# A change to a kernel

A Trainium2 kernel in raw Bass. Each change is traced through the code before it is run; then its result is given, and at the end why.

## The inputs

From the reference program:

~~~python
kernel_name = 'mk_pixart_seq_d2_seqx_r8_73e909'
~~~

The reference program's inputs, by name, type and shape:

~~~text
x: float32 [2, 512, 128]
ctx_1024: float32 [2, 77, 128]
cond_1024: float32 [2, 128]
L0_xcond_ln1_g: float32 [128]
L0_xcond_ln1_b: float32 [128]
L0_xcond_aff1_w: float32 [128, 256]
L0_xcond_aff1_b: float32 [256]
L0_xcond_ln2_g: float32 [128]
L0_xcond_ln2_b: float32 [128]
L0_xcond_aff2_w: float32 [128, 256]
L0_xcond_aff2_b: float32 [256]
L0_xcond_sa_qw: float32 [128, 128]
L0_xcond_sa_qb: float32 [128]
L0_xcond_sa_kw: float32 [128, 128]
L0_xcond_sa_kb: float32 [128]
L0_xcond_sa_vw: float32 [128, 128]
L0_xcond_sa_vb: float32 [128]
L0_xcond_sa_ow: float32 [128, 128]
L0_xcond_sa_ob: float32 [128]
L0_xcond_ca_qw: float32 [128, 128]
L0_xcond_ca_qb: float32 [128]
L0_xcond_ca_kw: float32 [128, 128]
L0_xcond_ca_kb: float32 [128]
L0_xcond_ca_vw: float32 [128, 128]
L0_xcond_ca_vb: float32 [128]
L0_xcond_ca_ow: float32 [128, 128]
L0_xcond_ca_ob: float32 [128]
L0_xcond_ffn_w1: float32 [128, 512]
L0_xcond_ffn_b1: float32 [512]
L0_xcond_ffn_w2: float32 [512, 128]
L0_xcond_ffn_b2: float32 [128]
L1_xcond_ln_gamma: float32 [128]
L1_xcond_ln_beta: float32 [128]
L1_xcond_Wq: float32 [128, 128]
L1_xcond_Wk: float32 [128, 128]
L1_xcond_Wv: float32 [128, 128]
L1_xcond_router_W: float32 [384, 3]
L1_xcond_router_b: float32 [3]
L1_xcond_e_w1: float32 [3, 384, 256]
L1_xcond_e_b1: float32 [3, 256]
L1_xcond_e_w2: float32 [3, 256, 128]
L1_xcond_e_b2: float32 [3, 128]
L1_xcond_gate_w1: float32 [384, 128]
L1_xcond_gate_b1: float32 [128]
L1_xcond_gate_w2: float32 [128, 128]
L1_xcond_gate_b2: float32 [128]
L1_xcond_out_w: float32 [128, 128]
L1_xcond_out_b: float32 [128]
~~~

## The kernel

This version passes the check below. Parts that the changes do not touch are left out, as marked.

~~~python
from contextlib import ExitStack
import concourse.bass as bass
from concourse import mybir
F32 = mybir.dt.float32
BF16 = mybir.dt.bfloat16
ALU = mybir.AluOpType
ACT = mybir.ActivationFunctionType
AX = mybir.AxisListType
B, L, D = 2, 512, 128
H, DH = 16, 8
LC = 77
DFF = 512
P = 128
QT = L // P
E, RH = 3, 256
RC = RH // P
NE = E * RC + 1
NF = DFF // P
EPS = 1e-5
SCALE = 1.0 / (DH ** 0.5)
SCALE1 = D ** -0.5
HEADS = 4
GROUPS = H // HEADS
PARTS = 3
Q_RUNS = [(0, 0, 3), (3, 1, 2), (5, 2, 1)]
K_RUNS = [(5, None, 1), (3, None, 2), (0, None, 3)]
STACK_DMAS = 16 * 3
STRIP_DMAS = 16 * 2
STACK = 6 * DH
STRIP = 64
VECTORS = [("ln1_g", 1), ("ln1_b", 1), ("aff1_b", 2), ("ln2_g", 1), ("ln2_b", 1), ("aff2_b", 2),
           ("sa_qb", 1), ("sa_kb", 1), ("sa_vb", 1), ("sa_ob", 1), ("ca_qb", 1), ("ca_kb", 1),
           ("ca_vb", 1), ("ca_ob", 1), ("ffn_b1", DFF // P), ("ffn_b2", 1), ("ln_gamma", 1),
           ("ln_beta", 1), ("e_b1", E * RC), ("gate_b1", 1), ("e_b2", E),
           ("cond", B)]
EARLY = [("vec", sum(n for _, n in VECTORS)), ("aff1_w", 2 * D), ("sa_qw", D), ("sa_kw", D),
         ("sa_vw", D)]
LATE = [("ctxT", B * LC), ("ca_kw", D), ("ca_vw", D), ("Wk", D), ("WqT", D), ("Wv", D),
        ("sa_ow", D), ("ca_qw", D), ("ca_ow", D), ("aff2_w", 2 * D), ("ffn_w1", DFF),
        ("ffn_w2", DFF), ("router_W", 3 * E), ("e_w1", 3 * E * RH), ("e_w2", E * RC * D),
        ("gate_w1", 3 * D), ("gate_w2", D), ("out_w", D)]
def places(fields):
    at, out = 0, {}
    for name, n in fields:
        out[name] = at
        at += n
    return out, at
VEC_AT, _ = places(VECTORS)
EARLY_AT, EARLY_N = places(EARLY)
LATE_AT, LATE_N = places(LATE)
SELF, CROSS = 0, 1
TWO_ONES = 1 + 0x3F80 / 2 ** 23
EVENTS = (4 * QT, 4)
OPENING = 2
LEAD = 8
BLOCKS = [(kind, k) for k in range(H // 4) for kind in ("q", "k")]
BUILT = H // 4
FIRST = 4
K_SLOTS = (0, 1, 2, 0, 1, 0)
Q_SLOTS = (0, 0, 0, 1, 1, 2)
ROUND = (0, 1, "M", "M", 2, "V", 3, "M", "M")
WITH_V = ROUND.index("V")
RING = GROUPS
HIDDEN_RING = (3, 6)
CHUNKS = (NE - 1,) + tuple(range(NE - 1))
def plan():
    steps = []
    units = [(kind, b, g) for kind in (SELF, CROSS) for b in range(B) for g in range(GROUPS)]
    rounds = [(u, kt) for u in units for kt in range(QT if u[0] == SELF else 1)]
    todo = [(u, e) for u in units for e in range(EVENTS[u[0]])]
    due = {}
    reach = 2 * GROUPS
    def maxima(last_unit):
        if todo and units.index(todo[0][0]) < last_unit:
            u, e = todo.pop(0)
            steps.append(("maxima", u, e))
            if e == EVENTS[u[0]] - 1:
                steps.append(("split",) + u)
    def put(n, place, step):
        due.setdefault((n, place), []).append(step)
    fill = [("turn_in",), ("block", 4), ("block", 5), ("block", 6), ("block", 7), ("early_v", 0)]
    later = [("early_q",), ("early_k",), ("early_v", 1)]
    steps.append(("stack0",))
    maxima(1)
    for n in range(EVENTS[SELF] - 1):
        maxima(1)
        if n % 2 and fill:
            steps.append(fill.pop(0))
    maxima(2)
    maxima(2)
    steps.append(later.pop(0))
    steps.append(("mrows",) + units[0])
    for n in range(LEAD - 2):
        maxima(2)
        if n % 2 == 0 and later:
            steps.append(later.pop(0))
    steps.append(("stack1",))
    put(0, len(ROUND) - 1, ("ctx_k",))
    put(1, len(ROUND) - 1, ("ctx_v",))
    put(1, len(ROUND) - 1, ("stack_x",))
    put(3, 0, ("strips_q1",))
    put(7, 0, ("strips_k1",))
    for n, step in ((3, "small_ln"), (4, "small_hidden"), (7, "small_router")):
        put(n, len(ROUND) - 1, (step,))
    put(11, 0, ("strips_x",))
    for n in range(3):
        put(11 + n, len(ROUND) - 1, ("fold", n))
    for n, (unit, kt) in enumerate(rounds):
        kind, b, g = unit
        at = units.index(unit)
        last = kt == (QT if kind == SELF else 1) - 1
        if unit == (CROSS, 1, 0):
            steps.append(("values",) + rounds[n - 1] + (n - 1,))
            chain = [step for where in sorted(due) for step in due[where] if step[0] != "reach"]
            due.clear()
            gather, natural, normalise, turn, project, residual = chain
            def group_maxima():
                for _ in range(EVENTS[CROSS]):
                    maxima(len(units))
            steps.extend([gather, ("xblock", 0), ("xblock", 1), natural, normalise, ("xblock", 2)])
            group_maxima()
            steps.extend([turn, ("xblock", 3)])
            group_maxima()
            steps.extend([project, residual, ("xblock", 4), ("mrows", CROSS, 1, 0), ("xblock", 5), ("norm", 0, 0)])
            group_maxima()
            steps.extend([("mrows", CROSS, 1, 1), ("xblock", 6), ("xblock", 7), ("norm_back", 0, 0)])
            group_maxima()
            for c in range(NF):
                steps.append(("ffn1", 0, c))
                if c < 2:
                    steps.append(("mrows", CROSS, 1, GROUPS - 2 + c))
            for c in range(NF):
                put(n + c // 2, WITH_V - 1 + 2 * (c % 2), ("ffn2", 0, c))
            put(n + 2, 0, ("norm", 1, 0))
            put(n + 3, len(ROUND) - 1, ("norm_back", 1, 0))
        if kind == SELF and kt == 2 and units[at + 1][0] == SELF:
            put(n, WITH_V + 2, ("mrows",) + units[at + 1])
        if unit == (SELF, 1, GROUPS - 1):
            put(n, WITH_V + 2, ("mrows", CROSS, 0, kt))
        if last and g % 2 == 1:
            r = g // 2
            put(n + 1, WITH_V + 1, ("gather", kind, b, r))
            put(n + 2, 0 if kind == SELF else WITH_V + 1, ("natural", kind, b, r))
            put(n + 2, 1 if kind == SELF else WITH_V + 2, ("normalise", kind, b, r))
            if r == 1:
                put(n + 2, WITH_V + 2, ("turn", kind, b))
                put(n + 3, WITH_V - 1, ("project", kind, b))
                put(n + 3, WITH_V, ("residual", kind, b))
                if kind == SELF:
                    put(n + 3, len(ROUND) - 1, ("queries", b))
                    put(n + 4, 1, ("rests", b))
                    put(n + 5, len(ROUND) - 1, ("reach", (3 + b) * GROUPS))
                    if b == 0:
                        put(n + 7, len(ROUND) - 1, ("strips_q",))
        for place, token in enumerate(ROUND):
            for step in due.pop((n, place), []):
                if step[0] == "reach":
                    reach = step[1]
                else:
                    steps.append(step)
            if token == "M":
                maxima(reach)
            elif token == "V" and n and unit != (CROSS, 1, 0):
                steps.append(("values",) + rounds[n - 1] + (n - 1,))
            elif token == "V":
                pass
            else:
                steps.append(("scores", unit, kt, n, token))
                steps.append(("exps", unit, kt, n, token))
# ... lines 170 to 188 left out
def hidden(b, first, end):
    return [(half, b, c) for c in range(first, end) for half in ("hidden_x", "hidden_ev")]
def counts(steps):
    seen, out = {}, []
    for s in steps:
        k = s[0]
        out.append(seen.get(k, 0))
        seen[k] = out[-1] + 1
    return out
def block_program(nc, x_nat, x_T, early, late, router_b, rows, out):
    steps = plan()
    nth = counts(steps)
    TURNS = {"mrows": "mT_out", "natural": "o_out", "turn": "oT_out", "project": "x_out",
             "queries": "rest_qx", "ctx_k": "kxf_out", "ctx_v": "v1_out", "small_ln": "ln_copied",
             "small_hidden": "hidden_copied", "small_router": "router_copied", "fold": "fold_out"}
    bank_reader, before = [], ("v_out", 2)
# ... lines 205 to 208 left out
        elif st[0] in TURNS:
# ... lines 210 to 220 left out
    ROUNDS = sum(s[0] == "scores" for s in steps) // HEADS
    CROSS_1 = ROUNDS - GROUPS
    split_nth = {s[1:]: nth[i] for i, s in enumerate(steps) if s[0] == "split"}
    mrows_nth = {s[1:]: nth[i] for i, s in enumerate(steps) if s[0] == "mrows"}
    queries_nth = {s[1]: nth[i] for i, s in enumerate(steps) if s[0] == "queries"}
    with ExitStack() as ctx:
        def sb(name, shape, dt=F32):
            return ctx.enter_context(nc.sbuf_tensor(name, shape, dt))
        def psum(name, shape, dt=F32):
            return ctx.enter_context(nc.psum_tensor(name, shape, dt))
        def sem(name):
            return ctx.enter_context(nc.semaphore(name))
# ... lines 233 to 251 left out
        QS = sb("QS", [P, B, H // 2, L], BF16)
        KS = sb("KS", [P, B, H // 2, L], BF16)
        QX = sb("QX", [P, B, H // 2, L], BF16)
        KX = sb("KX", [P, H // 2, B * LC], BF16)
# ... lines 256 to 265 left out
        VS = sb("VS", [P, B * QT, H, 32])
        VX = sb("VX", [LC, B, H, 32])
        PT = sb("PT", [P, 2, HEADS, L])
# ... lines 269 to 272 left out
        U = sb("U", [P, 2, L])
        rden = sb("rden", [P, 2, QT, 8])
        O = sb("O", [P, QT, D])
        OT = sb("OT", [P, L])
        csa = sb("csa", [P, 2])
        kT1 = sb("kT1", [P, B * LC])
        kfold = sb("kfold", [P, B * LC])
        v1 = sb("v1", [LC, B, D])
        hbias = sb("hbias", [P, E * RC + 1, B])
        rbias = sb("rbias", [P, B, E])
        hT = VS[:, :, :, :].rearrange("p (b a) h c -> p b (a h c)", b=B).rearrange("p b (f t) -> p b f t", t=L)
        s1 = sb("s1", [P, B, QT, LC])
        mx1 = sb("mx1", [P, B, QT])
        sum1 = sb("sum1", [P, B, QT])
        rec1 = sb("rec1", [P, B, QT])
        p1T = sb("p1T", [LC, B, L])
        evT = sb("evT", [P, B, L])
        lg = sb("lg", [P, B, QT, E])
        rmx = sb("rmx", [P, B, QT])
        rsum = sb("rsum", [P, B, QT])
        rrec = sb("rrec", [P, B, QT])
        ehf = [w[:, :, :, :].rearrange("p b k t -> p (b k t)").bitcast(F32) for w in (QS, KS)]
        acc = PT[:, 0, 0:2, :]
        gT = PT[:, 0, 2:4, :]
        y = PT[:, 1, 0:2, :]
        S = psum("S", [P, 3, 512])
        ST = psum("ST", [P, 3, 512])
        UP = psum("UP", [P, 512])
        MB = psum("MB", [P, 512])
        MB16 = MB[:, :].bitcast(BF16)
        def bank(b, i):
            n = 4 * b + i
            if n < 4:
                return ST[:, n, :] if n < 3 else S[:, 2, :]
            return [S[:, 0, :], S[:, 1, :], UP[:, :], MB[:, :]][n - 4]
        def block_bank(n):
            if n < FIRST:
                return [ST[:, 2, :], S[:, 2, :], ST[:, 0, :], MB[:, :]][n]
            return [ST[:, 1, :], ST[:, 2, :], ST[:, 0, :]][(n - FIRST) % 3]
        def mlp_bank(b, c):
            return S[:, c % 2, :] if b == 0 else bank(b, c)
        def mlp_out_bank(b):
            return S[:, 0, :] if b == 0 else bank(b, 3)
        def eh(b, c):
            return ehf[b][:, c * L:(c + 1) * L]
        def norm_bank(site, b, i):
            return S[:, i, :] if (site, b) == (1, 0) else bank(b, i)
        def hidden_bank(b, c):
            if b == 0:
                return bank(0, c % HIDDEN_RING[0])
            return [bank(1, 0), bank(1, 1), bank(0, 2), bank(0, 3), bank(0, 0), bank(0, 1)][c % HIDDEN_RING[1]]
        def expert_bank(b, e):
            return [bank(0, 3), bank(0, 1), bank(0, 2)][e] if b == 0 else [bank(1, 3), bank(1, 1), bank(0, 2)][e]
        def gate_bank(b):
            return bank(0, 3) if b == 0 else bank(1, 2)
        scr_q = nc.dram_tensor("scr_q", [B + 1, 6, P, L], BF16, kind="Internal").ap()
        scr_k = nc.dram_tensor("scr_k", [B, 6, P, L], BF16, kind="Internal").ap()
        scr_kx = nc.dram_tensor("scr_kx", [6, P, B * LC], BF16, kind="Internal").ap()
        def ve(name, i=0, n=1):
            at = EARLY_AT["vec"] + VEC_AT[name] + i
            return w_early[:, at:at + n]
        def we(name, i=0, n=D):
            at = EARLY_AT[name] + i * D
            return w_early[:, at:at + n]
        def wl(name, i=0, n=D):
            at = LATE_AT[name] + i * D
            return w_late[:, at:at + n]
        names = """ld_x0 ld_x1 ld_early ld_xT ld_late ld_small ident16_set ident_set consts ones_set vs_set late_set zeros_set
            selq_zero selk_zero selq_set selk_set kones_set
            aff_ready aff_out stats_out rstd_in rstd_out bn_out normed_out normT_ready xnT_out0 xnT_out1
            q_ready k_ready v_ready q1_out k1_out v_out q2_out k2_out rest_q rest_k q3_out k3_out
            block_ready block_act block_dve qf_ready qf_out split1
            stack_q0 stack_k0 strips_0 stack_q1 stack_k1 stack_qx0 stack_kx strips_1 strips_qx0 xblock_ready xblock_act
            ctx_ready ctx_v_ready kxf_out split_x strips_kx vx_out kT1_out v1_out
            ln_ready hidden_ready router_ready ln_copied hidden_copied router_copied
            mod_step mod2_step mod2_out small_out
            s_ready max_out mp1 mp2 mparts mrows_ready mT_out mrows_in0 mrows_in1
            st_ready exp_out u_ready u_out nat_ready rden_out o_out turn_ready oT_out
            proj_ready x_out qx_ready qx1_out qxf_out split_qx rest_qx qx2_out qx3_out
            n_ready n_stats n_aggr n_var n_rstd n_normed nT_ready nT_out0 nT_out1
            f_ready f_out f2_ready x3_out l_s_ready l_max l_sub l_exp l_sum l_rec l_p l_pT l_pT_out
            l_ev l_ev_out r_ready r_lg r_mx r_sub r_exp r_sum r_rec r_p
            fold_ready fold_out x3_nat a0_step a0_out
            e_ready e_out gate_ready gate_sum gate_out expert_ready acc_step acc_out t_out y_out
            stored""".split()
        s = {n: sem(n) for n in names}
        block = ctx.enter_context(nc.Block())
        def stack(eng, scr, dense, runs, done, parts):
            for at, first, times in runs:
                name, n = parts[times - 1 if first is None else first]
                eng.wait_ge(s[name], n)
                if first is None:
                    src = dense[:, 0:times, :]
                else:
                    src = dense[:, first:first + 1, :].to_broadcast([P, times, dense.shape[2]])
                eng.dma_start(scr[at:at + times].rearrange("i p t -> p i t"), src).then_inc(done, 16)
        def strips(eng, dst, scr, done, k0=0):
            for q in range(2):
                src = scr[:, 64 * q:64 * q + 64, :].rearrange("i (d k) t -> i d k t", d=DH)
                eng.dma_start(dst[STRIP * q:STRIP * q + STACK, k0:, :].rearrange("p k t -> p (k t)"),
                              src[:, :, k0:, :].rearrange("i d k t -> i d (k t)")).then_inc(done, 16)
        @block.sync
        def _(sp):
            sp.dma_start(xn[:, 0:QT, :], x_nat[:, 0:QT, :]).then_inc(s["ld_x0"], 16)
            sp.dma_start(w_early[:, :], early).then_inc(s["ld_early"], 16)
            sp.dma_start(xn[:, QT:B * QT, :], x_nat[:, QT:B * QT, :]).then_inc(s["ld_x1"], 16)
            sp.dma_start(w_late[:, :], late).then_inc(s["ld_late"], 16)
            sp.dma_start(xT[:, :, :], x_T).then_inc(s["ld_xT"], 16)
            sp.dma_start(rb_row[:, :], router_b).then_inc(s["ld_small"], 16)
            sp.dma_start(wide_rows[:, :, :], rows).then_inc(s["ld_small"], 16)
            for i, step in enumerate(steps):
                if step[0] == "mrows":
                    kind, b, g = step[1:]
                    n = nth[i]
                    sp.wait_ge(s["mT_out"], n + 1)
                    dst = QS if kind == SELF else QX
                    for q in range(2):
                        row = STRIP * q + STACK
                        sp.dma_start(dst[row:row + PARTS, b, 2 * g:2 * g + 2, :],
                                     mT[2 * PARTS * q:2 * PARTS * (q + 1), n % 2, :]
                                     ).then_inc(s[f"mrows_in{n % 2}"], 16)
                elif step[0] == "stack1":
                    stack(sp, scr_q[1], part1[:, 0, :, :], Q_RUNS, s["stack_q1"], [("split1", x) for x in (1, 3, 4)])
                    stack(sp, scr_k[1], part1[:, 1, :, :], K_RUNS, s["stack_k1"], [("split1", x) for x in (5, 7, 8)])
                elif step[0] == "strips_q1":
                    sp.wait_ge(s["stack_q1"], STACK_DMAS)
                    strips(sp, QS[:, 1, :, :], scr_q[1], s["strips_1"])
                elif step[0] == "strips_k1":
                    sp.wait_ge(s["late_set"], 1)
                    sp.wait_ge(s["stack_k1"], STACK_DMAS)
                    strips(sp, KS[:, 1, :, :], scr_k[1], s["strips_1"])
                elif step[0] == "stack_x":
                    stack(sp, scr_kx, partx[:, :, :], K_RUNS, s["stack_kx"], [("split_x", x) for x in (1, 3, 4)])
                elif step[0] == "strips_x":
                    sp.wait_ge(s["ones_set"], 2)
                    sp.wait_ge(s["stack_kx"], STACK_DMAS)
                    strips(sp, KX[:, :, :], scr_kx, s["strips_kx"])
            for b in range(B):
                for half in range(2):
                    sp.wait_ge(s["y_out"], 2 * b + half + 1)
                    sp.dma_start(out[b, half * L // 2:(half + 1) * L // 2, :].rearrange("(t p) d -> p t d", p=P),
                                 y[:, b, half * L // 2:(half + 1) * L // 2].rearrange("p (t d) -> p t d", d=D)
                                 ).then_inc(s["stored"], 16)
            sp.wait_ge(s["stored"], 2 * 16 * B)
        @block.gpsimd
        def _(pool):
            g = nc.gpsimd
            def select_ones(t, n, sem, pattern):
                pool.wait_ge(s["zeros_set"], n)
                g.affine_select(out=t, in_=t, compare_op=ALU.not_equal, fill=1.0, base=0, pattern=pattern,
                                channel_multiplier=1).then_inc(sem, 1)
            g.memset(ident16[:, :], 0.0).then_inc(s["zeros_set"], 1)
            select_ones(ident16[:, :], 1, s["ident16_set"], [[-1, P]])
            g.memset(selk[:, :, :, :].bitcast(F32), 0.0).then_inc(s["selk_zero"], 1)
            g.memset(ident[:, :], 0.0).then_inc(s["zeros_set"], 1)
            select_ones(ident[:, :], 2, s["ident_set"], [[-1, P]])
            g.memset(half[:, :], -0.5).then_inc(s["zeros_set"], 1)
            def ones_columns(t, sem):
                v = t.rearrange("p a (r s j) c -> p (a r) s j c", s=2, j=HEADS)
                for sl in range(2):
                    g.memset(v[:, :, sl, :, 16 * sl + DH], 1.0).then_inc(sem, 1)
            pool.wait_ge(s["zeros_set"], 3)
            for b in range(B):
                pool.wait_ge(s["rstd_in"], b + 1)
                g.tensor_tensor(rstd[:, b * QT:(b + 1) * QT], rstd[:, b * QT:(b + 1) * QT],
                                half[:, b * QT:(b + 1) * QT], ALU.pow).then_inc(s["rstd_out"], 1)
            g.memset(ones_row[:, :], 1.0).then_inc(s["consts"], 1)
            def parts_of(full, dense, sem, n):
                g.tensor_copy(dense[:, 0, :], full).then_inc(sem, 1)
                pool.wait_ge(sem, n + 1)
                g.tensor_tensor(full, full, dense[:, 0, :], ALU.subtract).then_inc(sem, 1)
                pool.wait_ge(sem, n + 2)
                g.tensor_copy(dense[:, 1, :], full).then_inc(sem, 1)
                pool.wait_ge(sem, n + 3)
                g.tensor_tensor(dense[:, 2, :], full, dense[:, 1, :], ALU.subtract).then_inc(sem, 1)
            for i, step in enumerate(steps):
                if step[0] == "split":
                    n = nth[i]
                    sl = n % RING
                    k, b, grp = step[1:]
                    pool.wait_ge(s["max_out"], event_at[(k, b, grp), EVENTS[k] - 1] + 1)
                    if n >= RING:
                        pool.wait_ge(s["mrows_ready"], n - RING + 1)
                    g.tensor_copy(mpart[:, sl, :, :, 0, :], negm[:, sl, :, :, :]).then_inc(s["mp1"], 1)
                    pool.wait_ge(s["mp1"], 2 * n + 1)
                    g.tensor_tensor(mrest[:, sl, :, :, :], negm[:, sl, :, :, :], mpart[:, sl, :, :, 0, :], ALU.subtract).then_inc(s["mp1"], 1)
                    pool.wait_ge(s["mp1"], 2 * n + 2)
                    g.tensor_copy(mpart[:, sl, :, :, 1, :], mrest[:, sl, :, :, :]).then_inc(s["mp2"], 1)
                    pool.wait_ge(s["mp2"], n + 1)
                    g.tensor_tensor(mpart[:, sl, :, :, 2, :], mrest[:, sl, :, :, :], mpart[:, sl, :, :, 1, :], ALU.subtract).then_inc(s["mparts"], 1)
                elif step[0] == "stack0":
                    stack(g, scr_q[0], part[:, 0, :, :], Q_RUNS, s["stack_q0"], [(x, 1) for x in ("q1_out", "q2_out", "q3_out")])
                    stack(g, scr_k[0], part[:, 1, :, :], K_RUNS, s["stack_k0"], [(x, 1) for x in ("k1_out", "k2_out", "k3_out")])
                    g.memset(KS[:, 0, BUILT:, :].bitcast(F32), TWO_ONES).then_inc(s["ones_set"], 1)
                    g.memset(KX[:, :, :].bitcast(F32), TWO_ONES).then_inc(s["ones_set"], 1)
                    g.memset(VS[:, 0:QT, :, :], 0.0).then_inc(s["vs_set"], 1)
                    pool.wait_ge(s["vs_set"], 1)
                    ones_columns(VS[:, 0:QT, :, :], s["vs_set"])
                    pool.wait_ge(s["ones_set"], 1)
                    pool.wait_ge(s["stack_q0"], STACK_DMAS)
                    strips(g, QS[:, 0, :, :], scr_q[0], s["strips_0"], BUILT)
                    pool.wait_ge(s["stack_k0"], STACK_DMAS)
                    strips(g, KS[:, 0, :, :], scr_k[0], s["strips_0"], BUILT)
                    g.memset(VS[:, QT:, :, :], 0.0).then_inc(s["vs_set"], 1)
                    g.memset(KS[:, 1, :, :].bitcast(F32), TWO_ONES).then_inc(s["late_set"], 1)
                    g.memset(VX[:, :, :, :], 0.0).then_inc(s["late_set"], 1)
                    pool.wait_ge(s["vs_set"], 4)
                    ones_columns(VS[:, QT:, :, :], s["vs_set"])
                    pool.wait_ge(s["late_set"], 2)
                    ones_columns(VX[:, :, :, :], s["late_set"])
                elif step[0] in ("early_q", "early_k"):
                    j = int(step[0] == "early_k")
                    pool.wait_ge(s["qf_out"], j + 1)
                    parts_of(qkf[:, j, :], part1[:, j, :, :], s["split1"], 4 * j)
                elif step == ("queries", 0):
                    pool.wait_ge(s["qxf_out"], 1)
                    parts_of(rest[:, 0, :], part[:, 0, :, :], s["split_qx"], 0)
                    stack(g, scr_q[B], part[:, 0, :, :], Q_RUNS, s["stack_qx0"], [("split_qx", x) for x in (1, 3, 4)])
                elif step[0] == "strips_q":
                    m = mrows_nth[SELF, 1, 2]
                    pool.wait_ge(s[f"mrows_in{m % 2}"], 32 * (m // 2 + 1))
                    pool.wait_ge(s["stack_qx0"], STACK_DMAS)
                    strips(g, QX[:, 0, :, :], scr_q[B], s["strips_qx0"])
                elif step[0] == "ctx_k":
                    pool.wait_ge(s["kxf_out"], 1)
                    parts_of(restx[:, :], partx[:, :, :], s["split_x"], 0)
                elif step[0] == "small_router":
                    pool.wait_ge(s["router_copied"], 1)
                    for j in range(2):
                        last = g.tensor_scalar(aff[:, 1, j, :], smalls[:, B * j:B * j + B], ve("aff2_b", j), None, ALU.add)
                    last.then_inc(s["mod2_step"], 1)
                    pool.wait_ge(s["mod2_step"], 1)
                    g.tensor_scalar(lnA[:, 1, :], aff[:, 1, 0, :], ve("ln2_g"), None, ALU.mult)
                    g.tensor_scalar(lnB[:, 1, :], aff[:, 1, 0, :], ve("ln2_b"), None, ALU.mult).then_inc(s["mod2_step"], 1)
                    pool.wait_ge(s["mod2_step"], 2)
                    g.tensor_tensor(lnB[:, 1, :], lnB[:, 1, :], aff[:, 1, 1, :], ALU.add).then_inc(s["mod2_out"], 1)
                    at = 2 * B
                    g.tensor_tensor(csa[:, 0:1], smalls[:, at:at + 1], ve("sa_ob"), ALU.add)
                    g.tensor_tensor(csa[:, 1:2], smalls[:, at + 1:at + 2], ve("ca_ob"), ALU.add)
                    at += 2
                    for b in range(B):
                        hp = smalls[:, at:at + B * NE].rearrange("p (c b) -> p c b", b=B)
                        g.tensor_tensor(hbias[:, 0:NE - 1, b], hp[:, 0:NE - 1, b], ve("e_b1", 0, NE - 1), ALU.add)
                        g.tensor_tensor(hbias[:, NE - 1:NE, b], hp[:, NE - 1:NE, b], ve("gate_b1"), ALU.add)
                    at += B * NE
                    g.tensor_copy(rbias[:, :, :], smalls[:, at:at + B * E].rearrange("p (b e) -> p b e", b=B)).then_inc(s["small_out"], 1)
                elif step[0] == "norm":
                    b = step[2]
                    pool.wait_ge(s["n_var"], nth[i] + 1)
                    g.tensor_tensor(rstd[:, b * QT:(b + 1) * QT], rstd[:, b * QT:(b + 1) * QT],
                                    half[:, b * QT:(b + 1) * QT], ALU.pow).then_inc(s["n_rstd"], 1)
        @block.tensor
        def _(pe):
            mm = nc.tensor.matmul
            pe.wait_ge(s["ld_early"], 16)
            cond = ve("cond", 0, B)
            for i in range(2):
                last = mm(MB[:, B * i:B * i + B], we("aff1_w", i), cond, start=True, stop=True)
            last.then_inc(s["aff_ready"], 1)
            pe.wait_ge(s["ident16_set"], 1)
            pe.wait_ge(s["ident_set"], 1)
            wide = ident16[:, :].unsqueeze(1).to_broadcast([P, QT, P])
            def warm():
                for _ in range(OPENING):
                    mm(UP[:, :], ident16[:, :], wide, start=True, stop=True)
            warm()
            def turn_in(b, dst):
                for t in range(QT):
                    pe.wait_ge(s["normed_out"], b * QT + t + 1)
                    last = nc.tensor.transpose(dst[:, t * P:(t + 1) * P], normed[:, b * QT + t, :], ident[:, :])
                last.then_inc(s["normT_ready"], 1)
            def project_v(b, dst):
                for t in range(QT):
                    last = mm(dst[:, t * P:(t + 1) * P], xnT[:, b, t * P:(t + 1) * P], we("sa_vw"), start=True, stop=True)
                last.then_inc(s["v_ready"], 1)
            turn_in(0, ST[:, 0, :])
            warm()
            pe.wait_ge(s["xnT_out0"], 1)
            mm(S[:, 0, :], we("sa_qw"), xnT[:, 0, :], start=True, stop=True).then_inc(s["q_ready"], 1)
            mm(S[:, 1, :], we("sa_kw"), xnT[:, 0, :], start=True, stop=True).then_inc(s["k_ready"], 1)
            def block_part(n, p):
                kind, k = BLOCKS[n]
                sel, j = (selq, 0) if kind == "q" else (selk, 1)
                return mm(block_bank(n), sel[:, p, k, :], part[:, j, p, :], start=(p == 0), stop=(p == PARTS - 1))
            pe.wait_ge(s["selq_set"], 6)
            pe.wait_ge(s["selk_set"], 6)
            pe.wait_ge(s["mod_step"], 1)
            for p, (qs, ks) in enumerate((("q1_out", "k1_out"), ("q2_out", "k2_out"), ("q3_out", "k3_out"))):
                for j, done in enumerate((qs, ks)):
                    pe.wait_ge(s[done], 1)
                    for n in range(j, FIRST, 2):
                        last = block_part(n, p)
                        if p == PARTS - 1:
                            last.then_inc(s["block_ready"], 1)
            def maxima(unit, e):
                kind, b, g = unit
                n = event_at[unit, e]
                if n < 3:
                    pe.wait_ge(*((s["rest_q"], 1), (s["rest_k"], 1), (s["block_dve"], 1))[n])
                if kind == SELF and b == 0 and g >= GROUPS // 2:
                    pe.wait_ge(s["strips_0"], 2 * STRIP_DMAS)
                elif kind == SELF and b == 0:
                    pe.wait_ge(s["block_dve"], 1)
                    pe.wait_ge(s["block_act"], 4 * g + 2 * (e // 2 % 2) + 1)
                elif kind == SELF:
                    pe.wait_ge(s["strips_1"], 2 * STRIP_DMAS)
                elif b == 0:
                    pe.wait_ge(s["strips_qx0"], STRIP_DMAS)
                    pe.wait_ge(s["strips_kx"], STRIP_DMAS)
                else:
                    pe.wait_ge(s["xblock_act"], g + 1)
                    pe.wait_ge(s["max_out"], event_at["xblock", 2 * g + 1] + 1)
                if n >= 3:
                    pe.wait_ge(s["max_out"], n - 2)
                p = e % 2
                r = slice(STRIP * p, STRIP * p + STACK)
                if kind == SELF:
                    i, jj = e // 4, e // 2 % 2
                    last = mm(S[:, n % 3, :], QS[r, b, 2 * g + jj, i * P:(i + 1) * P],
                              KS[r, b, 2 * g + jj, :], start=True, stop=True)
                else:
                    for t in range(2):
                        for jj in range(2):
                            q0 = (2 * (e // 2) + t) * P
                            last = mm(S[:, n % 3, (2 * t + jj) * LC:(2 * t + jj + 1) * LC],
                                      QX[r, b, 2 * g + jj, q0:q0 + P], KX[r, 2 * g + jj, b * LC:(b + 1) * LC],
                                      start=True, stop=True)
                last.then_inc(s["s_ready"], 1)
            def scores(unit, kt, n, j):
                kind, b, g = unit
                if n == 0:
                    pe.wait_ge(s["block_act"], len(BLOCKS) - 1)
                if n == CROSS_1:
                    pe.wait_ge(s["xblock_act"], GROUPS)
                m = mrows_nth[unit]
                pe.wait_ge(s[f"mrows_in{m % 2}"], 32 * (m // 2 + 1))
                k = HEADS * n + j
                if k >= 3:
                    pe.wait_ge(s["exp_out"], k - 2)
                r = slice(STRIP * (j % 2), STRIP * (j % 2) + STACK + PARTS)
                block = 2 * g + j // 2
                if kind == SELF:
                    mm(ST[:, k % 3, :], KS[r, b, block, kt * P:(kt + 1) * P], QS[r, b, block, :],
                       start=True, stop=True).then_inc(s["st_ready"], 1)
                else:
                    mm(ST[0:LC, k % 3, :], KX[r, block, b * LC:(b + 1) * LC], QX[r, b, block, :],
                       start=True, stop=True).then_inc(s["st_ready"], 1)
            def values(unit, kt, n):
                kind, b, g = unit
                nk = QT if kind == SELF else 1
                first = g % 2 == 0 and kt == 0
                final = g % 2 == 1 and kt == nk - 1
                w = (kind * B + b) * 2 + g // 2
                if first:
                    if w:
                        pe.wait_ge(s["u_out"], w)
                    else:
                        pe.wait_ge(s["v_out"], 2 * B)
                    if kind == CROSS:
                        pe.wait_ge(s["vx_out"], 2)
                        if b == 1:
                            pe.wait_ge(s["xblock_act"], GROUPS)
                pe.wait_ge(s["exp_out"], HEADS * (n + 1))
                for j in range(HEADS):
                    h = HEADS * g + j
                    if kind == SELF:
                        last = mm(UP[32 * j:32 * j + 32, :], VS[:, b * QT + kt, h, :], PT[:, n % 2, j, :],
                                  start=first, stop=final)
                    else:
                        last = mm(UP[32 * j:32 * j + 32, :], VX[:, b, h, :], PT[0:LC, n % 2, j, :],
                                  start=first, stop=final)
                last.then_inc(s["u_ready"], 1)
            for i, step in enumerate(steps):
                kind = step[0]
                if kind in TURNS:
# ... lines 648 to 663 left out
                elif kind == "xblock":
                    k = step[1]
                    if k % 2:
                        n = event_at[step]
                        pe.wait_ge(s["max_out"], n - 2)
                        dst, done = S[:, n % 3, :], "s_ready"
                    else:
                        dst, done = (ST[:, 2, :], UP[:, :])[k // 2 % 2], "xblock_ready"
                        if k == 0:
                            pe.wait_ge(s["exp_out"], HEADS * CROSS_1)
                        elif k == 2:
                            pe.wait_ge(s["u_out"], 3 * B)
                        else:
                            pe.wait_ge(s["xblock_act"], k // 2 - 1)
                    for p, out in enumerate(("qx1_out", "qx2_out", "qx3_out")):
                        if k == 0:
                            pe.wait_ge(s[out], 1)
                        last = mm(dst, selq[:, p, k, :], part[:, 0, p, :], start=(p == 0), stop=(p == PARTS - 1))
                    last.then_inc(s[done], 1)
                elif kind == "turn_in":
                    turn_in(1, UP[:, :])
# ... lines 685 to 855 left out
        def _(act):
            a = nc.scalar.activation
            def first_part(ps, bias, dense, out_sem):
                a(dense, ps, ACT.Identity, bias=bias).then_inc(out_sem, 1)
# ... lines 860 to 867 left out
            def values_out(b, ps):
                act.wait_ge(s["v_ready"], b + 1)
                act.wait_ge(s["vs_set"], 3 * b + 3)
                dst = VS[:, b * QT:(b + 1) * QT, :, :].rearrange("p a (r s j) c -> p (a r) s j c", s=2, j=HEADS)
                src = ps.rearrange("p (ar s j d) -> p ar s j d", s=2, j=HEADS, d=DH)
                for sl in range(2):
                    nc.scalar.copy(dst[:, :, sl, :, 16 * sl:16 * sl + DH], src[:, :, sl, :, :]).then_inc(s["v_out"], 1)
            act.wait_ge(s["q_ready"], 1)
            first_part(S[:, 0, :], ve("sa_qb"), part[:, 0, 0, :], s["q1_out"])
# ... lines 877 to 882 left out
            def block_out(n, ready):
                kind, k = BLOCKS[n]
                act.wait_ge(s["block_ready"], ready)
                if kind == "q":
                    a(QS[:, 0, k, :], block_bank(n), ACT.Identity).then_inc(s["block_act"], 1)
                else:
                    a(KS[:, 0, k, :], block_bank(n), ACT.Identity, bias=kones[:, :]).then_inc(s["block_act"], 1)
            block_out(0, 1)
            block_out(2, 2)
            act.wait_ge(s["kones_set"], 1)
            block_out(3, 4)
            for i, step in enumerate(steps):
# ... lines 895 to 905 left out
                elif kind == "xblock" and step[1] % 2 == 0:
                    k = step[1]
                    act.wait_ge(s["xblock_ready"], k // 2 + 1)
                    nc.scalar.copy(QX[:, 1, k, :], ST[:, 2, :] if k // 2 % 2 == 0 else UP[:, :]).then_inc(s["xblock_act"], 1)
                elif kind == "turn_in":
                    act.wait_ge(s["normT_ready"], 2)
# ... lines 912 to 923 left out
                elif kind == "ctx_v":
                    act.wait_ge(s["ctx_v_ready"], 1)
                    act.wait_ge(s["late_set"], 4)
                    dst = VX[:, :, :, :].rearrange("p a (r s j) c -> p (a r) s j c", s=2, j=HEADS)
                    src = MB[0:LC, 0:B * D].rearrange("p (ar s j d) -> p ar s j d", s=2, j=HEADS, d=DH)
                    for sl in range(2):
                        nc.scalar.copy(dst[:, :, sl, :, 16 * sl:16 * sl + DH], src[:, :, sl, :, :]).then_inc(s["vx_out"], 1)
                    nc.scalar.copy(v1[:, :, :], MB[0:LC, B * D:2 * B * D].rearrange("p (b d) -> p b d", b=B)).then_inc(s["v1_out"], 1)
                elif kind == "small_ln":
# ... lines 933 to 959 left out
                elif kind == "queries":
# ... lines 961 to 964 left out
                    else:
                        act.wait_ge(s["stack_qx0"], STACK_DMAS)
                        first_part(MB[:, :], ve("ca_qb"), part[:, 0, 0, :], s["qx1_out"])
                elif kind == "norm_back":
# ... lines 969 to 1014 left out
        def _(dve):
# ... lines 1016 to 1019 left out
            for slot, p in enumerate(Q_SLOTS):
                v.tensor_copy(slot_of(selq, p, slot), dense_columns(ident16)).then_inc(s["selq_set"], 1)
            v.tensor_reduce(kones[:, :], ident16[:, :].rearrange("p (q c) -> p q c", q=2)[:, :, STACK:STACK + PARTS],
                            AX.XY, ALU.add).then_inc(s["kones_set"], 1)
            def moments_in(b):
                dve.wait_ge(s[f"ld_x{b}"], 16)
                for t in range(b * QT, (b + 1) * QT):
                    v.bn_stats(stats[:, t, :], xn[:, t, :]).then_inc(s["bn_out"], 1)
                for t in range(b * QT, (b + 1) * QT):
                    dve.wait_ge(s["bn_out"], t + 1)
                    last = v.bn_aggr(mv[:, t, :], stats[:, t, :])
                last.then_inc(s["stats_out"], 1)
                dve.wait_ge(s["stats_out"], b + 1)
                v.tensor_scalar(rstd[:, b * QT:(b + 1) * QT], mv[:, b * QT:(b + 1) * QT, 1], EPS, None, ALU.add).then_inc(s["rstd_in"], 1)
            def normalise_in(b):
                dve.wait_ge(s["rstd_out"], b + 1)
                for t in range(b * QT, (b + 1) * QT):
                    v.tensor_scalar(normed[:, t, :], xn[:, t, :], mv[:, t, 0:1], rstd[:, t:t + 1],
                                    ALU.subtract, ALU.mult).then_inc(s["normed_out"], 1)
# ... lines 1039 to 1043 left out
            def later_parts(ps, bias, dense, rem, n, outs):
                first, r, second, third = [s[x] for x in outs]
                dve.wait_ge(first, n)
                v.scalar_tensor_tensor(rem, ps, bias, dense[:, 0, :], ALU.add, ALU.subtract).then_inc(r, 1)
                dve.wait_ge(r, n)
                v.tensor_copy(dense[:, 1, :], rem).then_inc(second, 1)
                dve.wait_ge(second, n)
                v.tensor_tensor(dense[:, 2, :], rem, dense[:, 1, :], ALU.subtract).then_inc(third, 1)
# ... lines 1052 to 1060 left out
            dve.wait_ge(s["kones_set"], 1)
            v.tensor_scalar(KS[:, 0, 0, :], block_bank(1), kones[:, :], None, ALU.add).then_inc(s["block_dve"], 1)
            for i, step in enumerate(steps):
                kind = step[0]
# ... lines 1065 to 1077 left out
                elif kind == "xblock" and step[1] % 2:
                    n = event_at[step]
                    dve.wait_ge(s["s_ready"], n + 1)
                    v.tensor_copy(QX[:, 1, step[1], :], S[:, n % 3, :]).then_inc(s["max_out"], 1)
                elif kind == "normalise":
                    n = nth[i]
# ... lines 1084 to 1120 left out
                elif kind == "norm_back":
# ... lines 1122 to 1125 left out
                    for t in range(QT):
                        k = b * QT + t
                        src = xn[:, k, :] if site else norm_bank(site, b, 0)[:, t * P:(t + 1) * P]
                        last = v.tensor_scalar(normed[:, k, :], src, mv[:, k, 0:1],
                                               rstd[:, k:k + 1], ALU.subtract, ALU.mult)
                    last.then_inc(s["n_normed"], 1)
# ... lines 1132 to 1208 left out
def e_w1(wl, c, part):
    if c == E * RC:
        return wl("gate_w1", part)
    return wl("e_w1", (part * E + c // RC) * RC + c % RC)
def router_w(w_late, part):
    at = LATE_AT["router_W"] + part * E
    return w_late[:, at:at + E]
def slot_of(sel, p, slot):
    return sel[:, p, :, :].rearrange("p k (q c) -> p k q c", q=2)[:, :, :, slot * DH:(slot + 1) * DH]
def dense_columns(ident16):
    return ident16[:, :].rearrange("p (q d k) -> p k q d", q=2, d=DH)
def last_round(steps, gather):
    _, kind, b, r = gather
    return max(s[3] for s in steps if s[0] == "values" and s[1] == (kind, b, 2 * r + 1))
def modulation(dve, v, s, aff, lnA, lnB, ps, ve, site, bias, g, bb, out_sem):
    for i in range(2):
        last = v.tensor_scalar(aff[:, site, i, :], ps[:, B * i:B * i + B], ve(bias, i), None, ALU.add)
    last.then_inc(s["mod_step"], 1)
    dve.wait_ge(s["mod_step"], 2 * site + 1)
    v.tensor_scalar(lnA[:, site, :], aff[:, site, 0, :], ve(g), None, ALU.mult)
    v.tensor_scalar(lnB[:, site, :], aff[:, site, 0, :], ve(bb), None, ALU.mult).then_inc(s["mod_step"], 1)
    dve.wait_ge(s["mod_step"], 2 * site + 2)
    v.tensor_tensor(lnB[:, site, :], lnB[:, site, :], aff[:, site, 1, :], ALU.add).then_inc(out_sem, 1)
def kernel(**inputs):
# ... lines 1233 to 1237 left out
    for k in ("sa_q", "sa_k", "ca_q", "ca_k"):
        a[k + "w"], a[k + "b"] = a[k + "w"][:, dense], a[k + "b"][dense]
    order = np.array([8 * q + 2 * g + jj for g in range(GROUPS) for jj in range(2) for q in range(2)])
    order = (order[:, None] * DH + np.arange(DH)).reshape(-1)
    for k in ("sa", "ca"):
        a[k + "_vw"], a[k + "_vb"], a[k + "_ow"] = a[k + "_vw"][:, order], a[k + "_vb"][order], a[k + "_ow"][order]
    def wide(w):
        n = w.shape[0] // P
        return w.reshape(n, P, -1).transpose(1, 0, 2).reshape(P, -1)
# ... lines 1247 to 1261 left out
    args = [nc.dram_tensor(k, v.shape, mybir.dt.from_np(v.dtype), kind="ExternalInput").ap() for k, v in feeds.items()]
    out = nc.dram_tensor("out_T", (B, L, D), F32, kind="ExternalOutput").ap()
# ... lines 1264 to 1267 left out
~~~

## The check

Each version is built for the chip and then run in the instruction-level simulator with its race detector on. The run must end, and the outputs must be finite and agree with the reference within bounds. A version can fail by a data race, a semaphore race, a deadlock, NaN or inf, wrong values, a read of memory that it has not written, or a refusal by the build. The simulator fills memory that was never written with NaN and refuses most reads of bytes that still belong to an earlier tile.

## Change 1, to the kernel above

~~~diff
--- before.py
+++ after.py
@@ -98,8 +98,8 @@
     put(0, len(ROUND) - 1, ("ctx_k",))
     put(1, len(ROUND) - 1, ("ctx_v",))
     put(1, len(ROUND) - 1, ("stack_x",))
-    put(3, 0, ("strips_q1",))
-    put(7, 0, ("strips_k1",))
+    put(3, 0, ("strips1", 0))
+    put(7, 0, ("strips1", 1))
     for n, step in ((3, "small_ln"), (4, "small_hidden"), (7, "small_router")):
         put(n, len(ROUND) - 1, (step,))
     put(11, 0, ("strips_x",))
@@ -342,7 +342,7 @@
             aff_ready aff_out stats_out rstd_in rstd_out bn_out normed_out normT_ready xnT_out0 xnT_out1
             q_ready k_ready v_ready q1_out k1_out v_out q2_out k2_out rest_q rest_k q3_out k3_out
             block_ready block_act block_dve qf_ready qf_out split1
-            stack_q0 stack_k0 strips_0 stack_q1 stack_k1 stack_qx0 stack_kx strips_1 strips_qx0 xblock_ready xblock_act
+            stack_q0 stack_k0 strips_0 stack_q1 stack_k1 stack_qx0 stack_kx strips_1_0 strips_1_1 strips_qx0_0 strips_qx0_1 xblock_ready xblock_act
             ctx_ready ctx_v_ready kxf_out split_x strips_kx vx_out kT1_out v1_out
             ln_ready hidden_ready router_ready ln_copied hidden_copied router_copied
             mod_step mod2_step mod2_out small_out
@@ -366,11 +366,11 @@
                 else:
                     src = dense[:, first:first + 1, :].to_broadcast([P, times, dense.shape[2]])
                 eng.dma_start(scr[at:at + times].rearrange("i p t -> p i t"), src).then_inc(done, 16)
-        def strips(eng, dst, scr, done, k0=0):
+        def strips(eng, dst, scr, done, k0=0, k1=H // 2):
             for q in range(2):
                 src = scr[:, 64 * q:64 * q + 64, :].rearrange("i (d k) t -> i d k t", d=DH)
-                eng.dma_start(dst[STRIP * q:STRIP * q + STACK, k0:, :].rearrange("p k t -> p (k t)"),
-                              src[:, :, k0:, :].rearrange("i d k t -> i d (k t)")).then_inc(done, 16)
+                eng.dma_start(dst[STRIP * q:STRIP * q + STACK, k0:k1, :].rearrange("p k t -> p (k t)"),
+                              src[:, :, k0:k1, :].rearrange("i d k t -> i d (k t)")).then_inc(done, 16)
         @block.sync
         def _(sp):
             sp.dma_start(xn[:, 0:QT, :], x_nat[:, 0:QT, :]).then_inc(s["ld_x0"], 16)
@@ -394,13 +394,13 @@
                 elif step[0] == "stack1":
                     stack(sp, scr_q[1], part1[:, 0, :, :], Q_RUNS, s["stack_q1"], [("split1", x) for x in (1, 3, 4)])
                     stack(sp, scr_k[1], part1[:, 1, :, :], K_RUNS, s["stack_k1"], [("split1", x) for x in (5, 7, 8)])
-                elif step[0] == "strips_q1":
+                elif step[0] == "strips1":
+                    k = step[1] * GROUPS
                     sp.wait_ge(s["stack_q1"], STACK_DMAS)
-                    strips(sp, QS[:, 1, :, :], scr_q[1], s["strips_1"])
-                elif step[0] == "strips_k1":
+                    strips(sp, QS[:, 1, :, :], scr_q[1], s[f"strips_1_{step[1]}"], k, k + GROUPS)
                     sp.wait_ge(s["late_set"], 1)
                     sp.wait_ge(s["stack_k1"], STACK_DMAS)
-                    strips(sp, KS[:, 1, :, :], scr_k[1], s["strips_1"])
+                    strips(sp, KS[:, 1, :, :], scr_k[1], s[f"strips_1_{step[1]}"], k, k + GROUPS)
                 elif step[0] == "stack_x":
                     stack(sp, scr_kx, partx[:, :, :], K_RUNS, s["stack_kx"], [("split_x", x) for x in (1, 3, 4)])
                 elif step[0] == "strips_x":
@@ -492,7 +492,8 @@
                     m = mrows_nth[SELF, 1, 2]
                     pool.wait_ge(s[f"mrows_in{m % 2}"], 32 * (m // 2 + 1))
                     pool.wait_ge(s["stack_qx0"], STACK_DMAS)
-                    strips(g, QX[:, 0, :, :], scr_q[B], s["strips_qx0"])
+                    for k in (0, GROUPS):
+                        strips(g, QX[:, 0, :, :], scr_q[B], s[f"strips_qx0_{k // GROUPS}"], k, k + GROUPS)
                 elif step[0] == "ctx_k":
                     pool.wait_ge(s["kxf_out"], 1)
                     parts_of(restx[:, :], partx[:, :, :], s["split_x"], 0)
@@ -575,9 +576,9 @@
                     pe.wait_ge(s["block_dve"], 1)
                     pe.wait_ge(s["block_act"], 4 * g + 2 * (e // 2 % 2) + 1)
                 elif kind == SELF:
-                    pe.wait_ge(s["strips_1"], 2 * STRIP_DMAS)
+                    pe.wait_ge(s[f"strips_1_{g // 2}"], 2 * STRIP_DMAS)
                 elif b == 0:
-                    pe.wait_ge(s["strips_qx0"], STRIP_DMAS)
+                    pe.wait_ge(s[f"strips_qx0_{g // 2}"], STRIP_DMAS)
                     pe.wait_ge(s["strips_kx"], STRIP_DMAS)
                 else:
                     pe.wait_ge(s["xblock_act"], g + 1)
~~~

### Trace

1. The diff, hunk by hunk.
   - `plan`: `("strips_q1",)` at round 3 and `("strips_k1",)` at round 7 become `("strips1", 0)` and `("strips1", 1)`.
   - names: `strips_1` becomes `strips_1_0`, `strips_1_1`; `strips_qx0` becomes `strips_qx0_0`, `strips_qx0_1`.
   - `strips`: new end `k1=H // 2` on the block axis of `dst` and `src`.
   - SP: one branch loads blocks `k:k + GROUPS` of QS[:, 1] and of KS[:, 1] from `scr_q[1]`, `scr_k[1]`.
   - Pool, `strips_q`: QX[:, 0] loaded in two halves from `scr_q[B]`.
   - PE `maxima`: waits on `strips_1_{g // 2}` and `strips_qx0_{g // 2}`.

2. Ranges in `strips`. H = 16, so `k1` defaults to 8, the whole block axis. The stack0 callers pass `BUILT` = 4 as `k0` and still cover 4:8; `strips_x` still covers 0:8. For `strips1`, GROUPS = 4 gives `k` = 0 and 4, so 0:4 and 4:8. The Pool loop `for k in (0, GROUPS)` gives the same two ranges. Together they cover each block once. `src` splits 64 rows as `(d k)` with d = 8, so k has 8 entries and the slice is in bounds. `"i d k t -> i d (k t)"` merges rows of 512 that are adjacent for consecutive k, so 0:4 merges to 2048 elements as 4:8 does. The destination is 48 partitions by 2048 elements, and the source is 6 by 8 by 2048. The sides match, the partition stays in dim 0, and both are BF16, so no cast is involved.

3. Semaphore totals. One `strips` call issues two DMAs of 16, hence 32 = `STRIP_DMAS`. `strips_1_0` receives Q 32 and K 32, total 64; PE waits for `2 * STRIP_DMAS` = 64. `strips_1_1` is the same. `strips_qx0_0` and `strips_qx0_1` receive 32 each and PE waits for 32 on each.
   Could a partial mix of DMAs meet a wait? The Trainium skill's DMA page warns that DMAs sharing a semaphore can fill each other's count below the total. Each wait here is for the full total of its semaphore, and no other printed line increments these names. A single pooled semaphore over both halves would have had that trouble at 64 of 128; the split names close it.

4. Does each reader wait for the half it reads? `maxima` reads blocks `2 * g + jj`. For g = 0 these are 0, 1; g = 1: 2, 3; g = 2: 4, 5; g = 3: 6, 7. `g // 2` is 0, 0, 1, 1, matching 0:4 and 4:8. This holds for QS, KS at b = 1, and QX at b = 0.
   `scores` reads the same rows plus rows 48..50 or 112..114 and has no strips wait; for these rows it waits on `mrows_in`. For unit (SELF, 1, 2), `mrows_in` follows `mT_out`, which follows that unit's split, which waits for `max_out` of event `EVENTS[k] - 1`. All its maxima matmuls, each behind the wait on `strips_1_1`, are therefore complete. They also precede it on PE. The same chain holds for (CROSS, 0, 2) with `strips_qx0_1`.

5. Can PE reach the second half before it is issued, and block SP? Opening maxima: `maxima(1)` runs 1 + 15 = 16 times, `maxima(2)` runs 2 + 6 = 8 times, total 24. Each round has four "M". Round n starts at event 24 + 4n, as long as `reach` allows. Unit (SELF, 1, 0) starts at event 64, so round 10; (SELF, 1, 1) at event 80, round 14; (SELF, 1, 2) at event 96, round 18. `strips1` 0 is placed in round 3 and `strips1` 1 in round 7, both earlier in program order. `reach` starts at 8 units, covering all SELF units.

6. Is SP able to pass the earlier K waits? At round 3, SP now waits for `late_set` 1 and `stack_k1` 48, where formerly only `stack_q1` was awaited.
   `stack_k1` is fed by SP's own three DMAs in `stack1`, a step before round 0; their `split1` waits up to 8 stand before that issue. Only completion remains.
   `late_set` 1 comes from Pool's memset of KS[:, 1] inside `stack0`. Pool handles `stack0` before any split, and SP has already passed `("mrows",) + units[0]`, which needs Pool's split 0. So that instruction was issued long before, and it needs nothing from round 3.
   The mrows step for unit 1 lies in round 2, ahead of `strips1` 0; unit 2's lies in round 6, ahead of `strips1` 1. Neither is starved by a wait that depends on it. No cycle forms.

7. Is the earlier K write into KS[:, 1] ordered with other accesses? The memset fills all of KS[:, 1] with `TWO_ONES`. Could `late_set` 1 be met by the VX memset instead? The Trainium skill says a Q7 core takes its share of the next instruction only after its share of the previous one, and completion needs all eight cores. The VX memset therefore cannot complete ahead of the KS one, so value 1 denotes the KS memset. The wait stands directly before the first K half, and the second half waits again.
   Strips write rows 0..47 and 64..111; rows 48..50 and 112..114 keep their ones. QS mrows write rows 48..50 and 112..114, disjoint from the strips. In the printed code nothing reads KS[:, 1] before the `b == 1` maxima. The `ehf` views alias QS and KS; each half's DMA completion is seen by PE matmuls before the self-attention of b = 1 ends.

8. DRAM side. `scr_q[1]` and `scr_k[1]` are written by stack DMAs, and both loads wait for all 48. `scr_q[B]` is waited for once by `pool.wait_ge(s["stack_qx0"], STACK_DMAS)` before both halves on the same issuing stream. No later writer of these scratch slices appears.

9. QX[:, 0] against mrows of CROSS, 0: rows 48.. and 112.. again, disjoint from the strips. QX[:, 1] is a different slice, filled by `xblock` and unaffected.

10. Step bookkeeping. `("strips1", 0)` has its own key in `counts`, so no other count shifts. The chain unpacked at (CROSS, 1, 0) takes leftovers of `due`; rounds 3 and 7 were popped long before, so six steps remain as before. `step[0] == "strips1"` collides with no other test. No stale `strips_1` or `strips_qx0` remains in the printed lines. Large parts of the ACT, DVE and PE programs are not printed, and a stale name there cannot be excluded by reading.

11. Semaphore supply. The name list sums to 150 before and 152 after. The Trainium skill gives 256 per NeuronCore; it does not say how many the builder can hand out. No SBUF or PSUM grows.

12. Weighing. No fault was found. The riskiest new access is the K half-load into KS[:, 1, 0:4] at round 3, four rounds earlier than before. It is closed by `sp.wait_ge(s["late_set"], 1)` and `sp.wait_ge(s["stack_k1"], STACK_DMAS)`. The second risk, reading the wrong half, is closed by `s[f"strips_1_{g // 2}"]` against blocks `2 * g + jj`. The forecast is that the version passes, with residual doubt in unprinted uses of the old names and the supply of semaphores.

Verdict before the run: it passes the check (chance of passing: 93 in 100).

### Result

The version passed the check. It also gave the right result on a Trainium2 chip.

## Why change 1 passed

A near version failed with a semaphore race:

~~~text
SemaphoreRace: PE (I-948) waits for semaphore $153 strips_1 >= 64, which can be met by SP (I-84) (incremented it to 16), SP (I-85) (incremented it to 32), SP (I-88) (incremented it to 48), SP (I-89) (incremented it to 64) and also by SP (I-94) (incremented it to 80), SP (I-95) (incremented it to 96), SP (I-98) (incremented it to 112), SP (I-99) (incremented it to 128): on hardware the wait may pass after either.
~~~

From that version to this one:

~~~diff
--- before.py
+++ after.py
@@ -343,5 +343,5 @@
             q_ready k_ready v_ready q1_out k1_out v_out q2_out k2_out rest_q rest_k q3_out k3_out
             block_ready block_act block_dve qf_ready qf_out split1
-            stack_q0 stack_k0 strips_0 stack_q1 stack_k1 stack_qx0 stack_kx strips_1 strips_qx0 xblock_ready xblock_act
+            stack_q0 stack_k0 strips_0 stack_q1 stack_k1 stack_qx0 stack_kx strips_1_0 strips_1_1 strips_qx0_0 strips_qx0_1 xblock_ready xblock_act
             ctx_ready ctx_v_ready kxf_out split_x strips_kx vx_out kT1_out v1_out
             ln_ready hidden_ready router_ready ln_copied hidden_copied router_copied
@@ -398,8 +398,8 @@
                     k = step[1] * GROUPS
                     sp.wait_ge(s["stack_q1"], STACK_DMAS)
-                    strips(sp, QS[:, 1, :, :], scr_q[1], s["strips_1"], k, k + GROUPS)
+                    strips(sp, QS[:, 1, :, :], scr_q[1], s[f"strips_1_{step[1]}"], k, k + GROUPS)
                     sp.wait_ge(s["late_set"], 1)
                     sp.wait_ge(s["stack_k1"], STACK_DMAS)
-                    strips(sp, KS[:, 1, :, :], scr_k[1], s["strips_1"], k, k + GROUPS)
+                    strips(sp, KS[:, 1, :, :], scr_k[1], s[f"strips_1_{step[1]}"], k, k + GROUPS)
                 elif step[0] == "stack_x":
                     stack(sp, scr_kx, partx[:, :, :], K_RUNS, s["stack_kx"], [("split_x", x) for x in (1, 3, 4)])
@@ -494,5 +494,5 @@
                     pool.wait_ge(s["stack_qx0"], STACK_DMAS)
                     for k in (0, GROUPS):
-                        strips(g, QX[:, 0, :, :], scr_q[B], s["strips_qx0"], k, k + GROUPS)
+                        strips(g, QX[:, 0, :, :], scr_q[B], s[f"strips_qx0_{k // GROUPS}"], k, k + GROUPS)
                 elif step[0] == "ctx_k":
                     pool.wait_ge(s["kxf_out"], 1)
@@ -577,7 +577,7 @@
                     pe.wait_ge(s["block_act"], 4 * g + 2 * (e // 2 % 2) + 1)
                 elif kind == SELF:
-                    pe.wait_ge(s["strips_1"], 2 * STRIP_DMAS * (g // 2 + 1))
+                    pe.wait_ge(s[f"strips_1_{g // 2}"], 2 * STRIP_DMAS)
                 elif b == 0:
-                    pe.wait_ge(s["strips_qx0"], STRIP_DMAS * (g // 2 + 1))
+                    pe.wait_ge(s[f"strips_qx0_{g // 2}"], STRIP_DMAS)
                     pe.wait_ge(s["strips_kx"], STRIP_DMAS)
                 else:
~~~

The riskiest place is PE's wait for the first half of QS[:, 1] and KS[:, 1] while the second half may also be in flight. `strips1` 0 and 1 sit in rounds 3 and 7, and the first b = 1 maxima can come in round 10, so nothing in the printed SP code makes the second half wait for the first to land. `pe.wait_ge(s[f"strips_1_{g // 2}"], 2 * STRIP_DMAS)` waits for 64, the whole total of its semaphore: four DMAs of 16. Only the half it names can supply them, and blocks `2 * g + jj` lie in that half.

The near version counted both halves on `strips_1` and waited for `2 * STRIP_DMAS * (g // 2 + 1)`, which is 64 for g = 0 and 1. The message lists SP I-84, I-85, I-88 and I-89 (up to 64) and also I-94, I-95, I-98 and I-99 (up to 128) as able to meet it. The deciding rule is in the message and in the Trainium skill's DMA page: DMAs in flight on one semaphore can fill a threshold below their common total.

The same form stood on `strips_qx0`, with 32 of 64 and two halves issued back to back. The message does not name it; likely the same race, not run separately. The original loads waited for the full 64 and 32.

The trace in hindsight. The forecast was right. Step 3 decided it: full total per semaphore, and "trouble at 64 of 128" is exactly the near version's message. Step 4 matched g to the half read. Recounted: 24 opening maxima, events 64, 80 and 96 at rounds 10, 14 and 18, semaphores 150 then 152. The result settles the doubts of steps 10 and 11 about stale names in left-out lines and semaphore supply. Step 4's chain through `mT_out` and step 6's reliance on it rest partly on left-out lines; the run agrees with them.

To carry over. When a load is split into pieces that are waited for separately, check that each wait asks for the full total of a semaphore that only its own piece increments, or that the increments of the later piece are ordered after that wait or after the increments it counts. Otherwise a threshold at part of a shared DMA count can be filled by the later piece.
